# Reordering the start of the AdaLN block: modulation weight loads, gate-row products and the SBUF overlay of the setup tensors

A Trainium2 kernel in raw Bass, reviewed for correctness before it was run.

## The reference

~~~python
import numpy as np
import jax
import jax.numpy as jnp
def _softmax(x, axis=-1):
    return jax.nn.softmax(x, axis=axis)
def _gelu(x):
    return jax.nn.gelu(x, approximate=True)
def _silu(x):
    return jax.nn.silu(x)
def _sigmoid(x):
    return jax.nn.sigmoid(x)
def _layernorm(x, axis=-1, eps=1e-05):
    m = jnp.mean(x, axis=axis, keepdims=True)
    v = jnp.var(x, axis=axis, keepdims=True)
    return (x - m) / jnp.sqrt(v + eps)
def _scatter_add(tgt, idx, src, axis=0):
    return tgt.at[idx].add(src)
def _segment_sum(src, seg, n):
    return jax.ops.segment_sum(src, seg, n)
kernel_name = 'mk_adaln_d1_jaxref_r8_4f4051'
def setup_inputs(seed: int=0):
    np.random.seed(seed)
    _w = jnp.asarray
    def _L0_attn_setup():
        import jax, jax.numpy as jnp
        import numpy as np
        DIM = 256
        NUM_HEADS = 16
        HEAD_DIM = DIM // NUM_HEADS
        WINDOW_SIZE = 384
        SCALE = HEAD_DIM ** (-0.5)
        NEG_INF = -1000000000.0
        def _window_mask(q_len: int, kv_len: int) -> jnp.ndarray:
            i = jnp.arange(q_len)[:, None]
            j = jnp.arange(kv_len)[None, :]
            start = jnp.maximum(0, kv_len - WINDOW_SIZE + i)
            allowed = (j >= start) & (j <= i)
            return ~allowed
        key = jax.random.key(seed)
        ks = jax.random.split(key, 6)
        B, N = (2, 256)
        x = jax.random.normal(ks[0], (B, N, DIM), dtype=jnp.float32)
        w_init = 0.02
        Wq = jax.random.normal(ks[1], (DIM, DIM), dtype=jnp.float32) * w_init
        Wk = jax.random.normal(ks[2], (DIM, DIM), dtype=jnp.float32) * w_init
        Wv = jax.random.normal(ks[3], (DIM, DIM), dtype=jnp.float32) * w_init
        Wo = jax.random.normal(ks[4], (DIM, DIM), dtype=jnp.float32) * w_init
        zeros = jnp.zeros((DIM,), dtype=jnp.float32)
        return {'x': x, 'Wq': Wq, 'bq': zeros, 'Wk': Wk, 'bk': zeros, 'Wv': Wv, 'bv': zeros, 'Wo': Wo, 'bo': zeros}
    _L0_attn_in = _L0_attn_setup()
    def _L0_ffn_setup():
        import jax, jax.numpy as jnp
        import numpy as np
        E, TOPK, H, I, NSH = (8, 2, 256, 640, 2)
        B, S = (2, 128)
        key = jax.random.key(seed)
        ks = jax.random.split(key, 8)
        sc = 0.02
        return {'x': jax.random.normal(ks[0], (B, S, H), dtype=jnp.float32), 'w_router': jax.random.normal(ks[1], (E, H), dtype=jnp.float32), 'wg': jax.random.normal(ks[2], (E, I, H), dtype=jnp.float32) * sc, 'wu': jax.random.normal(ks[3], (E, I, H), dtype=jnp.float32) * sc, 'wd': jax.random.normal(ks[4], (E, H, I), dtype=jnp.float32) * sc, 'sg': jax.random.normal(ks[5], (NSH, I, H), dtype=jnp.float32) * sc, 'su': jax.random.normal(ks[6], (NSH, I, H), dtype=jnp.float32) * sc, 'sd': jax.random.normal(ks[7], (NSH, H, I), dtype=jnp.float32) * sc}
    _L0_ffn_in = _L0_ffn_setup()
    _L0_c = _w((lambda *s: np.random.randn(*s).astype(np.float32) * 0.05)(4, 256))
    _L0_wmod = _w((lambda *s: np.random.randn(*s).astype(np.float32) * 0.05)(256, 6 * 256) * 256 ** (-0.5))
    _d = {'L0_attn_x': _L0_attn_in['x'], 'L0_attn_Wq': _L0_attn_in['Wq'], 'L0_attn_bq': _L0_attn_in['bq'], 'L0_attn_Wk': _L0_attn_in['Wk'], 'L0_attn_bk': _L0_attn_in['bk'], 'L0_attn_Wv': _L0_attn_in['Wv'], 'L0_attn_bv': _L0_attn_in['bv'], 'L0_attn_Wo': _L0_attn_in['Wo'], 'L0_attn_bo': _L0_attn_in['bo'], 'L0_ffn_w_router': _L0_ffn_in['w_router'], 'L0_ffn_wg': _L0_ffn_in['wg'], 'L0_ffn_wu': _L0_ffn_in['wu'], 'L0_ffn_wd': _L0_ffn_in['wd'], 'L0_ffn_sg': _L0_ffn_in['sg'], 'L0_ffn_su': _L0_ffn_in['su'], 'L0_ffn_sd': _L0_ffn_in['sd'], 'L0_c': _L0_c, 'L0_wmod': _L0_wmod}
    _x0 = _d['L0_attn_x']
    _d['L0_attn_x'] = jax.random.normal(jax.random.fold_in(jax.random.key(seed), 1), (4, 256, 256), dtype=_x0.dtype)
    del _x0
    return _d
def reference(L0_attn_x, L0_attn_Wq, L0_attn_bq, L0_attn_Wk, L0_attn_bk, L0_attn_Wv, L0_attn_bv, L0_attn_Wo, L0_attn_bo, L0_ffn_w_router, L0_ffn_wg, L0_ffn_wu, L0_ffn_wd, L0_ffn_sg, L0_ffn_su, L0_ffn_sd, L0_c, L0_wmod):
    def _L0_attn_ref(x, Wq, bq, Wk, bk, Wv, bv, Wo, bo):
        import jax, jax.numpy as jnp
        import numpy as np
        DIM = 256
        NUM_HEADS = 16
        HEAD_DIM = DIM // NUM_HEADS
        WINDOW_SIZE = 384
        SCALE = HEAD_DIM ** (-0.5)
        NEG_INF = -1000000000.0
        def _window_mask(q_len: int, kv_len: int) -> jnp.ndarray:
            i = jnp.arange(q_len)[:, None]
            j = jnp.arange(kv_len)[None, :]
            start = jnp.maximum(0, kv_len - WINDOW_SIZE + i)
            allowed = (j >= start) & (j <= i)
            return ~allowed
        B, N, C = x.shape
        H, D = (NUM_HEADS, HEAD_DIM)
        q = (x @ Wq.T + bq).reshape(B, N, H, D).transpose(0, 2, 1, 3)
        k = (x @ Wk.T + bk).reshape(B, N, H, D).transpose(0, 2, 1, 3)
        v = (x @ Wv.T + bv).reshape(B, N, H, D).transpose(0, 2, 1, 3)
        scores = jnp.einsum('bhqd,bhkd->bhqk', q, k) * SCALE
        mask = _window_mask(N, N)
        scores = jnp.where(mask[None, None], NEG_INF, scores)
        attn = jax.nn.softmax(scores, axis=-1)
        out = jnp.einsum('bhqk,bhkd->bhqd', attn, v)
        out = out.transpose(0, 2, 1, 3).reshape(B, N, C)
        return out @ Wo.T + bo
    def _L0_ffn_ref(x, w_router, wg, wu, wd, sg, su, sd):
        import jax, jax.numpy as jnp
        import numpy as np
        E, TOPK, H, I, NSH = (8, 2, 256, 640, 2)
        B, S = (2, 128)
        b, s, h = x.shape
        xt = x.reshape(-1, h)
        T = xt.shape[0]
        logits = jnp.einsum('th,eh->te', xt.astype(jnp.float32), w_router.astype(jnp.float32))
        scores = jax.nn.sigmoid(logits)
        topk_w, topk_i = jax.lax.top_k(scores, TOPK)
        topk_w = topk_w / jnp.sum(topk_w, axis=-1, keepdims=True)
        comb = jnp.zeros((T, E), dtype=xt.dtype)
        comb = comb.at[jnp.arange(T)[:, None], topk_i].add(topk_w.astype(xt.dtype))
        gate = jax.nn.silu(jnp.einsum('th,eih->tei', xt, wg))
        up = jnp.einsum('th,eih->tei', xt, wu)
        expert_out = jnp.einsum('tei,ehi->teh', gate * up, wd)
        out = jnp.einsum('te,teh->th', comb, expert_out)
        sgate = jax.nn.silu(jnp.einsum('th,jih->tji', xt, sg))
        sup = jnp.einsum('th,jih->tji', xt, su)
        out = out + jnp.einsum('tji,jhi->th', sgate * sup, sd)
        return out.reshape(b, s, h)
    x = L0_attn_x
    mod = (_silu(L0_c) @ L0_wmod).reshape(L0_c.shape[0], 6, 1, -1)
    sa, ca, ga, sb, cb, gb = (mod[:, 0], mod[:, 1], mod[:, 2], mod[:, 3], mod[:, 4], mod[:, 5])
    ga = (2 * (ga >= 0) - 1) * jnp.maximum(jnp.abs(ga), 0.25)
    gb = (2 * (gb >= 0) - 1) * jnp.maximum(jnp.abs(gb), 0.25)
    h = _layernorm(x, axis=-1) * (1 + ca) + sa
    x = x + ga * _L0_attn_ref(h, L0_attn_Wq, L0_attn_bq, L0_attn_Wk, L0_attn_bk, L0_attn_Wv, L0_attn_bv, L0_attn_Wo, L0_attn_bo)
    h = _layernorm(x, axis=-1) * (1 + cb) + sb
    x = x + gb * _L0_ffn_ref(h, L0_ffn_w_router, L0_ffn_wg, L0_ffn_wu, L0_ffn_wd, L0_ffn_sg, L0_ffn_su, L0_ffn_sd)
    return x
_drawn_inputs = setup_inputs
def setup_inputs(seed=0):
    import zlib
    import numpy as np
    out = dict(_drawn_inputs(seed))
    spreads = {'L0_attn_bq': (0.0, 0.8),
     'L0_attn_bk': (0.0, 0.8),
     'L0_attn_bv': (0.0, 0.8),
     'L0_attn_bo': (0.0, 0.331)}
    factors = {'L0_attn_Wq': 8.0,
     'L0_attn_Wk': 8.0,
     'L0_attn_Wv': 8.0,
     'L0_attn_Wo': 6.371,
     'L0_ffn_w_router': 8.0,
     'L0_ffn_wg': 8.0,
     'L0_ffn_wu': 8.0,
     'L0_ffn_wd': 8.0,
     'L0_ffn_sg': 6.048,
     'L0_ffn_su': 5.98,
     'L0_ffn_sd': 5.981}
    for name, (base, spread) in spreads.items():
        noise = np.random.default_rng([zlib.crc32(name.encode()), seed]).standard_normal(out[name].shape)
        drawn = base * np.exp(spread * noise) if base else spread * noise
        out[name] = jnp.asarray(drawn.astype(out[name].dtype))
    for name, factor in factors.items():
        out[name] = (out[name] * factor).astype(out[name].dtype)
    return out
~~~

## The kernel before

This version passed the check below.

Parts that the change does not touch are left out, as marked.

~~~python
import concourse.bass as bass
from concourse import mybir
from contextlib import ExitStack
B, N, C = 4, 256, 256
H, D = 16, 16
P = 128
T = B * N
NT = T // P
TB = N // P
KC = C // P
GH = 4
G = H // GH
E, NSH, I = 8, 2, 640
IT = I // P
TC = 512
NCH = T // TC
SCALE = float(D) ** -0.5
NEG_INF = -1.0e9
EPS = 1e-5
SA, CA, GA, SB, CB, GB = range(6)
WC = 2 * KC * P + C
TOPK = 2
SW = 2 * P
STEPS = TOPK * T // SW + E - 1
LATE_FROM = 3
SHARED_AT = (E - 1, E - 3)
UN = 2 * B
HD = D + 1
VS = (H - 1) * HD + P
STR = P // GH
FLOOR = -3.0e38
EXP_MAX = 87.0
def adaln_block_kernel(nc, x, c_t, wmod, wqk, bqk, low_rows, wv, bv, wo, bo, wr, experts, shared, out):
# ... lines 34 to 37 left out
    ALU = mybir.AluOpType
    ACT = mybir.ActivationFunctionType
    AX = mybir.AxisListType
    ds = bass.ds
    x_tiles = x.rearrange("(n p) c -> p n c", p=P)
    out_tiles = out.rearrange("(n p) c -> p n c", p=P)
    ctx = ExitStack()
    with ctx:
        def sb(name, shape, dt=fp32, where=ctx):
            return where.enter_context(nc.sbuf_tensor(name, shape, dt))
        def sem(name):
            return ctx.enter_context(nc.semaphore(name))
        ident = sb("ident", [P, P])
        x_sb = sb("x_sb", [P, NT, C])
        gb_b = sb("gb_b", [P, B, C])
        stats = sb("stats", [P, NT, 6])
        mv = sb("mv", [P, NT, 2])
        var_eps = sb("var_eps", [P, NT])
        rstd = sb("rstd", [P, NT])
        half = sb("half", [P, TB])
        cand = sb("cand", [P, NT, E])
        thr = sb("thr", [P, E, T // SW])
        before = sb("before", [P, E, E])
        step_no = sb("step_no", [1, STEPS, E])
        upper = sb("upper", [P, P], bf16)
        ones = sb("ones", [P, P], bf16)
        wr_hi = sb("wr_hi", [P, KC, P], f32r)
        wr_lo = sb("wr_lo", [P, KC, P], f32r)
        xg = sb("xg", [P, TB, C])
        a5 = ExitStack()
        xt_hi, xt_lo = ([sb("xt_" + part, [P, KC, SW], f32r, where=a5)] for part in ("hi", "lo"))
        a5.close()
        lg_t = sb("lg_t", [E, T])
        rt = {n: sb("r_" + n, [P, NT, E]) for n in ("z", "e", "p", "s", "eq1", "t1", "m1", "s2", "eq2", "t2", "m2", "slot", "u1", "u2")}
        rv = {n: sb("r_" + n, [P, NT]) for n in ("v1", "i1", "v2", "i2", "den", "rden", "c1", "c2", "f1", "f2")}
        chosen = sb("chosen", [P, NT, E], bf16)
# ... lines 74 to 94 left out
        y_shared = sb("y_shared", [P, NT, C], where=a3)
        xt_hi.append(sb("xt_hi_odd", [P, KC, SW], f32r, where=a3))
        xt_lo.append(sb("xt_lo_odd", [P, KC, SW], f32r, where=a3))
        a3.close()
        h_hi = sb("h_hi", [P, KC, T], f32r)
        h_lo = sb("h_lo", [P, KC, T], f32r)
        a1 = ExitStack()
        bv_b = sb("bv_b", [P, C], where=a1)
        wqk_raw = sb("wqk_raw", [P, G, 2 * KC * P], where=a1)
        bqk_sb = sb("bqk_sb", [P, 3, G], where=a1)
        low_sb = sb("low_sb", [P, 1], where=a1)
        mask = sb("mask", [P, 3 * P], where=a1)
        zeros = sb("zeros", [P, C], where=a1)
        wqk_hi = sb("wqk_hi", [P, 2 * KC * P], f32r, where=a1)
        wqk_lo = sb("wqk_lo", [P, 2 * KC * P], f32r, where=a1)
        q_sub = sb("q_sub", [P, T], f32r, where=a1)
        q_st = sb("q_st", [P, T], f32r, where=a1)
        k_parts = sb("k_parts", [P, 2, T], f32r, where=a1)
        kd = sb("kd", [P, 2, GH, T], f32r, where=a1)
        SR, TR = 4, 2
        a0 = ExitStack()
        mod_sb = sb("mod_sb", [P, 2, KC, B], where=a0)
        wmod_sb = sb("wmod_sb", [P, KC, 6 * C], where=a0)
        ct_sb = sb("ct_sb", [P, KC, B], where=a0)
        sc_sb = sb("sc_sb", [P, KC, B], where=a0)
        wr_sb = sb("wr_sb", [P, KC, P], where=a0)
        wv_raw = sb("wv_raw", [P, KC, C], where=a0)
        wv_hi = sb("wv_hi", [P, KC, C], f32r, where=a0)
        wv_lo = sb("wv_lo", [P, KC, C], f32r, where=a0)
        rows = sb("rows", [B, 2, C], where=a0)
        gate_abs = sb("gate_abs", [B, 2, C], where=a0)
        gate_sign = sb("gate_sign", [B, 2, C], where=a0)
        a0.close()
        p_sb = sb("p_sb", [P, SR, 6 * P], where=a1)
        rmax = sb("rmax", [P, SR, 4], where=a1)
        nmax = sb("nmax", [P, SR, 4], where=a1)
        p_t = sb("p_t", [P, TR, 6 * P], where=a1)
        rsum = sb("rsum", [P, TR, 4], where=a1)
        late_from = nc.sbuf_bytes_remaining
        attn = sb("attn", [P, NT, C], where=a1)
        a8 = ExitStack()
        rows_fin = sb("rows_fin", [B, 4, C], where=a8)
        a8.close()
        h_mean = sb("h_mean", [P, 2, TB, C], where=a1)
        y_gated = sb("y_gated", [P, 2, TB, C], where=a1)
# ... lines 140 to 148 left out
        wo_lo = sb("wo_lo", [P, KC, C], f32r, where=a1)
        bo_b = sb("bo_b", [P, C], where=a1)
        v_from = nc.sbuf_bytes_remaining
        v_sb = sb("v_sb", [P, NT, VS], where=a1)
# ... lines 153 to 168 left out
        ps = ctx.enter_context(nc.psum_tensor("ps", [P, 8, 512], fp32))
# ... lines 170 to 276 left out
        UE = NCH * IT
        QB = (0, 2 * P)
        slots_x = nc.dram_tensor("slots_x", (STEPS * SW, C), fp32).ap()
        slots_y = nc.dram_tensor("slots_y", (STEPS * SW, C), fp32).ap()
        rows_dram = nc.dram_tensor("rows_dram", (B, 4, C), fp32).ap()
        block = ctx.enter_context(nc.Block())
        def load_expert(sp, e):
            sp.dma_start(w_raw[:, e, :, :], experts[e].rearrange("p (i w) -> p i w", w=WC)).then_inc(s_we[e], 16)
        def load_shared(sp, j):
            sp.dma_start(w_raw[:, SHARED_AT[j], :, :], shared[j].rearrange("p (i w) -> p i w", w=WC)).then_inc(s_ws[j], 16)
        def step_of(dram, k):
            return dram[ds(k * SW, SW), :].rearrange("(t p) c -> p t c", p=P)
        @block.sync
        def _(sp):
            def load_x(b):
                sp.dma_start(x_sb[:, TB * b:TB * b + TB, :], x_tiles[:, TB * b:TB * b + TB, :]).then_inc(s_xload[b], 16)
            sp.sem_inc(s_yst, 16)
            load_x(0)
            load_x(1)
            sp.dma_start(wqk_raw[:, 0, :], wqk[:, 0, :]).then_inc(s_wqkl[0], 16)
            load_x(2)
            load_x(3)
            sp.dma_start(wv_raw[:, :, :], wv).then_inc(s_wvl, 16)
            sp.dma_start(wqk_raw[:, 1:G, :], wqk[:, 1:G, :]).then_inc(s_wqkl[1], 16)
            sp.dma_start(wo_raw[:, :, :], wo).then_inc(s_wol, 16)
            sp.wait_ge(s_kdz, 2)
            def k_to_strips(g):
                for ch in range(NCH):
                    sp.wait_ge(s_k, g * NCH + ch + 1)
                    for r in range(GH):
                        rows_r, tok = slice(STR * r, STR * r + STR), slice(ch * TC, (ch + 1) * TC)
                        sp.dma_start(kd[rows_r, :, r, tok].bitcast(fp32), k_parts[rows_r, :, tok].bitcast(fp32)).then_inc(s_kd[ch], 16)
            slots_by_row = slots_x.rearrange("(p r) c -> p r c", p=P)
            third = STEPS * SW // P // (G - 1)
            sp.wait_ge(s_zeros, 1)
            with sp.Fori(0, G - 1) as g:
                k_to_strips(g)
                sp.dma_start(slots_by_row[:, ds(g * third, third), :],
                             zeros[:, :].unsqueeze(1).to_broadcast([P, third, C])).then_inc(s_zero, 16)
# ... lines 316 to 355 left out
        def inverse_deviation(pool, k):
            t = slice(TB * (k % B), TB * (k % B) + TB)
            pool.wait_ge(s_mv, TB * (k + 1))
            pool.tensor_scalar(var_eps[:, t], mv[:, t, 1], EPS, None, ALU.add).then_inc(s_pstep, 1)
            pool.wait_ge(s_pstep, 4 + k if k < B else 7 + k)
            pool.tensor_tensor(rstd[:, t], var_eps[:, t], half[:, :], ALU.pow).then_inc(s_rstd, 1)
        @block.gpsimd
        def _(pool):
            pool.memset(ident[:, :], 0.0).then_inc(s_pstep, 1)
            pool.memset(mask[:, :], 0.0).then_inc(s_pstep, 1)
            pool.memset(half[:, :], -0.5).then_inc(s_pstep, 1)
            pool.memset(zeros[:, :], 0.0).then_inc(s_zeros, 1)
            pool.wait_ge(s_pstep, 3)
# ... lines 369 to 382 left out
            pool.memset(ones[:, :], 1.0).then_inc(s_const, 1)
            pool.wait_ge(s_wrs, 1)
            pool.tensor_tensor(wr_lo[:, :, :], wr_sb[:, :, :], wr_hi[:, :, :].bitcast(fp32), ALU.subtract).then_inc(s_wrs, 1)
            pool.wait_ge(s_wos, 1)
            pool.tensor_tensor(wo_lo[:, :, :], wo_raw[:, :, :], wo_hi[:, :, :].bitcast(fp32), ALU.subtract).then_inc(s_wos, 1)
# ... lines 388 to 398 left out
            pool.affine_select(out=upper[:, :], in_=upper[:, :], compare_op=ALU.is_ge, fill=0.0,
                               base=-1, pattern=[[1, P]], channel_multiplier=-1).then_inc(s_const, 1)
            pool.wait_ge(s_gstep, 7)
            pool.dma_start(rows_dram, rows_fin[:, :, :]).then_inc(s_rows, 16)
            pool.wait_ge(s_rows, 16)
            for i, dst in enumerate((ga_b, gb_b, sb_b, cb_b)):
                pool.dma_start(dst[:, :, :], rows_dram[:, i, :].partition_broadcast(P)).then_inc(s_gb, 16)
            pool.wait_ge(s_gb, 16 * 4)
            pool.wait_ge(s_small, 16 * 5)
            pool.tensor_tensor(y_gated.rearrange("p a t c -> p (a t) c"), ga_b[:, :, :],
                               bo_b[:, :].unsqueeze(1).to_broadcast([P, B, C]), ALU.mult).then_inc(s_xb, 1)
            pool.wait_ge(s_xb, 1)
            pool.wait_ge(s_xn, NT)
            for b in range(B):
                pool.tensor_tensor(x_sb[:, TB * b:TB * b + TB, :], x_sb[:, TB * b:TB * b + TB, :],
                                   y_gated.rearrange("p a t c -> p (a t) c")[:, b:b + 1, :].to_broadcast([P, TB, C]),
                                   ALU.add).then_inc(s_xb, 1)
            for b in range(B):
                inverse_deviation(pool, B + b)
# ... lines 418 to 424 left out
            for n in range(NT):
                for j in range(TOPK):
                    pool.indirect_dma_start(slots_x[:, :], bass.IndirectOffsetOnAxis(ap=slot_i[j][:, n:n + 1], axis=0),
                                            h_tok[:, n, :], None).then_inc(s_scat, 16)
            pool.wait_ge(s_sh, 2)
            for n in range(NT):
                pool.tensor_tensor(y_shared[:, n, :], y_shared[:, n, :], gb_b[:, n // TB, :], ALU.mult).then_inc(s_shg, 1)
            for n in range(NT):
                pool.wait_ge(s_shg, n + 1)
                pool.tensor_tensor(x_sb[:, n, :], x_sb[:, n, :], y_shared[:, n, :], ALU.add).then_inc(s_x3, 1)
            pool.wait_ge(s_steps, 2)
            full_steps = pool.value_load(step_i[0:1, STEPS:STEPS + 1], min_val=1, max_val=STEPS)
# ... lines 437 to 450 left out
        def ln_norm(dve, k):
            dve.wait_ge(s_rstd, k + 1)
            for t in range(TB):
                n = TB * (k % B) + t
# ... lines 455 to 469 left out
        def ln_full(dve, k):
# ... lines 471 to 474 left out
            for c in range(KC):
                dve.tensor_scalar(h_full[:, k % 2, c, :], ps[:, 6 + k % 2, c * N:(c + 1) * N],
                                  mod_sb[:, 1, c, b:b + 1], mod_sb[:, 0, c, b:b + 1],
                                  ALU.mult, ALU.add).then_inc(s_hful, 1)
        def ln_low(dve, k):
            b = k % B
            dve.wait_ge(s_hhi, k + 1)
            dve.tensor_tensor(h_lo[:, :, b * N:(b + 1) * N], h_full[:, k % 2, :, :],
                              h_hi[:, :, b * N:(b + 1) * N].bitcast(fp32), ALU.subtract).then_inc(s_hlo, 1)
        def products(pe, dst, pairs, start=True, stop=True, skip=False):
            for j, (a, m) in enumerate(pairs):
                last = pe.matmul(dst, a, m, start=start and j == 0, stop=stop and j == len(pairs) - 1,
# ... lines 487 to 490 left out
        LG_AT, RK_AT = 3, 8
        OUT_CHANNELS, OUT_PROJECT = {3: 0, 5: 1}, {4: 0, 6: 1}
        OUT_BANKS = ((7, 7), (7, 7), (4, 6), (5, 7))
        def attention_to_channels(pe, b):
            pe.wait_ge(s_at, 1 + (G - 1) * UN + UN // B * (b + 1))
            if b == 0:
                pe.wait_ge(s_q, G * NCH)
            if b == 1:
                pe.wait_ge(s_yg, b)
# ... lines 500 to 530 left out
        LEAD = 3
        def split_tile(u):
            e, i = divmod(u - (IT + 2), UE)
            return (e + 1, i) if e >= 0 and i < (IT if e == 0 else LEAD) else None
        def next_weights(e, eid, i):
            if e == 1:
                return w_raw[:, SHARED_AT[1], i, :]
            return w_raw[:, ds(eid, 1), i, :].rearrange("p a w -> p (a w)")
        PROJ_K, PROJ_Q = {1: 0, 5: 1}, {2: 0, 6: 1}
        PROJ_BANK = 7
        FIRST_BANKS = ((5, 4), (7, 6))
        @block.tensor
        def _(pe):
            pe.wait_ge(s_sc, 1)
            pe.wait_ge(s_wmod[0], 16)
            for i, m in enumerate((SA, CA)):
                for c in range(KC):
                    col = m * C + c * P
                    o = (i * KC + c) * B
                    last = products(pe, ps[:, 0, o:o + B],
                                    [(wmod_sb[:, k, col:col + P], sc_sb[:, k, :]) for k in range(KC)])
            last.then_inc(s_modp, 1)
            pe.wait_ge(s_ident, 1)
            for b in range(B):
                ln_transpose(pe, b)
            def rows_by_batch():
                pe.wait_ge(s_wmod[1], 16)
                pe.wait_ge(s_mod, 2)
                for i, m in enumerate((GA, GB, SB, CB)):
                    last = products(pe, ps[0:B, i // 2, (i % 2) * C:(i % 2 + 1) * C],
                                    [(sc_sb[:, k, :], wmod_sb[:, k, m * C:(m + 1) * C]) for k in range(KC)])
                last.then_inc(s_modp, 1)
            def value_products(b):
                pe.wait_ge(s_hlo, b + 1)
                if b >= 2:
                    pe.wait_ge(s_v, b - 1)
                for t in range(TB):
                    tok = slice((TB * b + t) * P, (TB * b + t + 1) * P)
                    pairs = []
                    for k in range(KC):
                        pairs += three(h_hi[:, k, tok], h_lo[:, k, tok], wv_hi[:, k, :], wv_lo[:, k, :])
                    last = products(pe, ps[:, 2 + b % 2, t * C:(t + 1) * C], pairs)
                last.then_inc(s_vp, 1)
            def project(m, g, ch, bank, done):
                tok = slice(ch * TC, (ch + 1) * TC)
                pairs = []
                for k in range(KC):
                    w = slice((m * KC + k) * P, (m * KC + k + 1) * P)
                    pairs += three(wqk_hi[:, w], wqk_lo[:, w], h_hi[:, k, tok], h_lo[:, k, tok])
                products(pe, ps[:, bank, :], pairs).then_inc(done, 1)
            def project_k(g, ch, bank):
                pe.wait_ge(s_wqks, g + 1)
                pe.wait_ge(s_q, g * NCH + ch)
                project(1, g, ch, bank, s_projk)
            def project_q(g, ch, bank):
                pe.wait_ge(s_k, g * NCH + ch + 1)
                project(0, g, ch, bank, s_projq)
            def scores(g, u):
                b, pair = u // 2, u % 2
                if u % (UN // NCH) == 0:
                    ch = u // (UN // NCH)
                    pe.wait_ge(s_q, g * NCH + ch + 1)
                    pe.wait_ge(s_kd[ch], (g + 1) * GH * 16)
                if not (isinstance(g, int) and g * UN + u < 2):
# ... lines 595 to 635 left out
                    if u in OUT_PROJECT and last:
                        project_out(pe, OUT_PROJECT[u])
                    if u in PROJ_K and not last:
                        project_k(g + 1, PROJ_K[u], PROJ_BANK)
                    if u in PROJ_Q and not last:
                        project_q(g + 1, PROJ_Q[u], PROJ_BANK)
            pe.wait_ge(s_wqks, 1)
            for ch in range(NCH):
                pe.wait_ge(s_hlo, (ch + 1) * TC // N)
                project(1, 0, ch, FIRST_BANKS[ch][0], s_projk)
                project(0, 0, ch, FIRST_BANKS[ch][1], s_projq)
                if ch == 0:
                    pe.wait_ge(s_wvs, 2)
                for b in range(ch * TC // N, (ch + 1) * TC // N):
                    value_products(b)
            rows_by_batch()
            pe.wait_ge(s_gstep, 3)
            for u in range(3):
                scores(0, u)
                if u == 0:
                    pe.wait_ge(s_v, B)
            transposes(0, 0)
            with pe.Fori(0, G - 1) as g:
                group(g)
            pe.wait_ge(s_wos, 2)
            group(G - 1, last=True)
            pe.wait_ge(s_at, 1 + G * UN)
            for b in range(2, B):
                attention_to_channels(pe, b)
            project_out(pe, 2)
            tokens_to_channels(pe, 0)
            project_out(pe, 3)
            tokens_to_channels(pe, 1)
            tokens_to_channels(pe, 2)
            def router(ch):
                pe.wait_ge(s_h2l, (ch + 1) * TC // N)
                tok = slice(ch * TC, (ch + 1) * TC)
                pairs = []
                for k in range(KC):
                    pairs += three(wr_hi[:, k, :], wr_lo[:, k, :], h_hi[:, k, tok], h_lo[:, k, tok])
                products(pe, ps[:, 4 + ch, :], pairs).then_inc(s_lg, 1)
            pe.wait_ge(s_wrs, 2)
            router(0)
            tokens_to_channels(pe, 3)
            def gate_up(u):
                ch, i = u // IT % NCH, u % IT
                if u % UE < IT:
                    pe.wait_ge(s_wlo, u // UE * IT + i + 1)
# ... lines 684 to 772 left out
            for i in range(LEAD):
                if i == 1:
                    down(NSH * UE - 1)
                step_gate_up(0, i, 0)
            pe.wait_ge(s_sh, 2)
            with pe.Fori(0, STEPS // 2) as pair:
                for odd in range(2):
                    k = pair * 2 + odd
                    step_tokens(k + 1, 7)
                    step_products(k, odd)
            step_products(STEPS - 1, 0, last=True)
        @block.scalar
        def _(act):
            act.sem_inc(s_yo, 2)
            act.dma_start(ct_sb[:, :, :], c_t).then_inc(s_ct, 16)
            act.dma_start(wmod_sb[:, :, 0:2 * C], wmod[:, :, 0:2 * C]).then_inc(s_wmod[0], 16)
            act.dma_start(bqk_sb[:, :, :], bqk).then_inc(s_small, 16)
            act.dma_start(low_sb[:, :], low_rows).then_inc(s_small, 16)
            act.dma_start(bv_b[:, :], bv.partition_broadcast(P)).then_inc(s_small, 16)
            act.dma_start(bo_b[:, :], bo.partition_broadcast(P)).then_inc(s_small, 16)
            act.dma_start(wmod_sb[:, :, 2 * C:6 * C], wmod[:, :, 2 * C:6 * C]).then_inc(s_wmod[1], 16)
            act.dma_start(wr_sb[:, :, :], wr).then_inc(s_small, 16)
            act.wait_ge(s_ct, 16)
            act.activation(sc_sb[:, :, :], ct_sb[:, :, :], ACT.Silu).then_inc(s_sc, 1)
            act.wait_ge(s_wqkl[0], 16)
            act.activation(wqk_hi[:, :], wqk_raw[:, 0, :], ACT.Copy).then_inc(s_wqkh, 1)
            for b in range(B):
                if b == 2:
                    act.wait_ge(s_wvl, 16)
                    act.activation(wv_hi[:, :, :], wv_raw[:, :, :], ACT.Copy).then_inc(s_wvs, 1)
                ln_high(act, b)
            def group_weights_high(g):
                act.wait_ge(s_projq, g * NCH)
                act.sem_inc(s_own, 1)
                act.activation(wqk_hi[:, :], wqk_raw[:, ds(g, 1), :].rearrange("p a w -> p (a w)"),
                               ACT.Copy).then_inc(s_wqkh, 1)
            def k_high(g, ch, bank, first=False):
                tok = slice(ch * TC, (ch + 1) * TC)
                act.wait_ge(s_projk, g * NCH + ch + 1)
                if not first:
                    act.wait_ge(s_kd[ch], g * GH * 16)
                act.sem_inc(s_own, 1)
                act.activation(k_parts[:, 0, tok], ps[:, bank, :], ACT.Identity, bias=bqk_sb[:, 2, ds(g, 1)]).then_inc(s_khi, 1)
            def q_high(g, ch, bank, first=False):
                tok = slice(ch * TC, (ch + 1) * TC)
                act.wait_ge(s_projq, g * NCH + ch + 1)
                if not first:
                    act.wait_ge(s_q, g * NCH + ch + 1 - NCH)
                act.sem_inc(s_own, 1)
                act.activation(q_sub[:, tok], ps[:, bank, :], ACT.Identity,
                               scale=low_sb[:, 0:1], bias=bqk_sb[:, 1, ds(g, 1)]).then_inc(s_qsub, 1)
            def exps(g, u):
                act.wait_ge(s_nm, g * UN + u + 1)
# ... lines 826 to 831 left out
                last.then_inc(s_exp, 1)
            def weights_out(g, u):
                act.wait_ge(s_t, g * UN + u + 1)
                act.activation(p_t[:, u % TR, 0:3 * P], ps[:, 4, 0:3 * P], ACT.Copy).then_inc(s_pta, 1)
            def group(g, last=False):
                for u in range(UN):
# ... lines 838 to 848 left out
                    if not (last and over):
                        weights_out(g + over, ahead)
                    if u in OUT_CHANNELS and last:
                        attention_high(OUT_CHANNELS[u])
            def attention_high(b):
                act.wait_ge(s_ot, b + 1)
                if b >= 2:
                    act.wait_ge(s_y, b - 1)
                act.activation(ot_hi[:, b % 2, :], ps[:, OUT_BANKS[b][0], :], ACT.Copy).then_inc(s_oth, 1)
            act.wait_ge(s_small, 16 * 5)
            for ch in range(NCH):
                k_high(0, ch, FIRST_BANKS[ch][0], first=True)
                q_high(0, ch, FIRST_BANKS[ch][1], first=True)
            act.activation(wr_hi[:, :, :], wr_sb[:, :, :], ACT.Copy).then_inc(s_wrs, 1)
            act.wait_ge(s_wol, 16)
            act.activation(wo_hi[:, :, :], wo_raw[:, :, :], ACT.Copy).then_inc(s_wos, 1)
            act.wait_ge(s_wqkl[1], 16)
            act.wait_ge(s_wrs, 2)
            exps(0, 0)
            weights_out(0, 0)
            exps(0, 1)
            with act.Fori(0, G - 1) as g:
                group(g)
            group(G - 1, last=True)
            for b in range(2, B):
                attention_high(b)
            def shared_high(i):
                act.activation(w_hi[:, i, :], w_raw[:, SHARED_AT[0], i, :], ACT.Copy).then_inc(s_wh, 1)
            act.wait_ge(s_ws[0], 16)
            for b in range(B):
                shared_high(b)
                channels_high(act, b)
            for i in range(B, IT):
# ... lines 882 to 886 left out
            for u in range(NSH * UE):
                if u == LG_AT:
                    act.wait_ge(s_rz, 1)
                    act.activation(rt["e"][:, :, :], rt["z"][:, :, :], ACT.Exp).then_inc(s_re, 1)
                act.wait_ge(s_gu, u + 1)
                if u >= 2:
# ... lines 893 to 911 left out
                if u == 0:
                    act.wait_ge(s_lg, NCH)
                    act.activation(lg_t[:, :], ps[0:E, 4:6, :].rearrange("p a w -> p (a w)"), ACT.Copy).then_inc(s_lgt, 1)
            act.wait_ge(s_dn, NSH * UE)
# ... lines 916 to 950 left out
        def _(dve):
            dve.sem_inc(s_at, 1)
            steps = {}
            def step(ins, s):
                steps[s.name] = steps.get(s.name, 0) + 1
                ins.then_inc(s, 1)
                dve.wait_ge(s, steps[s.name])
            def modulation():
                dve.wait_ge(s_modp, 1)
                half_cols = KC * B
                flat = mod_sb[:, :, :, :].rearrange("p a c b -> p (a c b)")
                dve.tensor_copy(flat[:, 0:half_cols], ps[:, 0, 0:half_cols]).then_inc(s_mod, 1)
                dve.tensor_scalar(flat[:, half_cols:2 * half_cols], ps[:, 0, half_cols:2 * half_cols], 1.0, None,
                                  ALU.add).then_inc(s_mod, 1)
                dve.wait_ge(s_mod, 2)
            def rows_out():
                dve.wait_ge(s_modp, 2)
                dve.tensor_copy(rows[:, 0:2, :], ps[0:B, 0, :].rearrange("b (i c) -> b i c", c=C)).then_inc(s_gstep, 1)
                dve.tensor_copy(rows_fin[:, 2, :], ps[0:B, 1, 0:C]).then_inc(s_gstep, 1)
                dve.tensor_scalar(rows_fin[:, 3, :], ps[0:B, 1, C:2 * C], 1.0, None, ALU.add).then_inc(s_gstep, 1)
            def gates():
                dve.wait_ge(s_gstep, 3)
                dve.scalar_tensor_tensor(out=gate_abs[:, :, :], in0=rows[:, 0:2, :], scalar=-1.0, in1=rows[:, 0:2, :],
                                         op0=ALU.mult, op1=ALU.max).then_inc(s_gstep, 1)
                dve.tensor_scalar(gate_sign[:, :, :], rows[:, 0:2, :], 0.0, 2.0, ALU.is_ge, ALU.mult).then_inc(s_gstep, 1)
                dve.wait_ge(s_gstep, 5)
                dve.tensor_scalar(gate_sign[:, :, :], gate_sign[:, :, :], 1.0, None, ALU.subtract).then_inc(s_gstep, 1)
                dve.wait_ge(s_gstep, 6)
                dve.scalar_tensor_tensor(out=rows_fin[:, 0:2, :], in0=gate_abs[:, :, :], scalar=0.25, in1=gate_sign[:, :, :],
                                         op0=ALU.max, op1=ALU.mult).then_inc(s_gstep, 1)
                dve.wait_ge(s_gstep, 7)
            for b in range(B):
                dve.wait_ge(s_xload[b], 16)
                ln_stats(dve, b)
                if b >= 1:
                    ln_norm(dve, b - 1)
                if b == 1:
                    modulation()
                if b == 2:
                    dve.wait_ge(s_wqkh, 1)
                    dve.tensor_tensor(wqk_lo[:, :], wqk_raw[:, 0, :], wqk_hi[:, :].bitcast(fp32), ALU.subtract).then_inc(s_wqks, 1)
                    ln_full(dve, 0)
            ln_full(dve, 1)
            ln_low(dve, 0)
            ln_norm(dve, B - 1)
            ln_low(dve, 1)
            ln_full(dve, 2)
            dve.wait_ge(s_wvs, 1)
            dve.tensor_tensor(wv_lo[:, :, :], wv_raw[:, :, :], wv_hi[:, :, :].bitcast(fp32), ALU.subtract).then_inc(s_wvs, 1)
            ln_full(dve, 3)
            ln_low(dve, 2)
            ln_low(dve, 3)
            def group_weights_low(g):
                dve.wait_ge(s_wqkh, g + 1)
                dve.tensor_tensor(wqk_lo[:, :], wqk_raw[:, ds(g, 1), :].rearrange("p a w -> p (a w)"),
                                  wqk_hi[:, :].bitcast(fp32), ALU.subtract).then_inc(s_wqks, 1)
            def k_low(g, ch, bank):
                tok = slice(ch * TC, (ch + 1) * TC)
                dve.wait_ge(s_khi, g * NCH + ch + 1)
                dve.scalar_tensor_tensor(out=k_parts[:, 1, tok], in0=ps[:, bank, :], scalar=bqk_sb[:, 2, ds(g, 1)],
                                         in1=k_parts[:, 0, tok].bitcast(fp32), op0=ALU.add, op1=ALU.subtract).then_inc(s_k, 1)
            def q_strips(g, ch, bank):
                tok = slice(ch * TC, (ch + 1) * TC)
                dve.wait_ge(s_qsub, g * NCH + ch + 1)
                dve.scalar_tensor_tensor(out=q_st[:, tok], in0=ps[:, bank, :], scalar=bqk_sb[:, 0, ds(g, 1)],
                                         in1=q_sub[:, tok].bitcast(fp32), op0=ALU.add, op1=ALU.subtract).then_inc(s_q, 1)
            def masked(g, u):
                pair = u % 2
# ... lines 1019 to 1029 left out
                dve.wait_ge(s_ttr, g * UN + u + 1)
                dve.tensor_scalar(nmax[:, u % SR, :], rmax[:, u % SR, :], -SCALE, None, ALU.mult).then_inc(s_nm, 1)
            def weights_out(g, u):
                dve.wait_ge(s_t, g * UN + u + 1)
                dve.tensor_copy(p_t[:, u % TR, 3 * P:6 * P], ps[:, 5, 0:3 * P]).then_inc(s_ptv, 1)
# ... lines 1035 to 1056 left out
            def residual(b):
                dve.wait_ge(s_yg, b + 1)
                tiles = slice(TB * b, TB * b + TB)
                dve.tensor_tensor(x_sb[:, tiles, :], x_sb[:, tiles, :], y_gated[:, b % 2, :, :], ALU.add).then_inc(s_x2, 1)
                dve.wait_ge(s_x2, b + 1)
                ln_stats(dve, B + b)
            def modulated(b):
                dve.wait_ge(s_mv, TB * (B + b + 1))
                for t in range(TB):
                    n = TB * b + t
                    dve.scalar_tensor_tensor(out=h_mean[:, b % 2, t, :], in0=x_sb[:, n, :], scalar=mv[:, n, 0:1],
                                             in1=cb_b[:, b, :], op0=ALU.subtract, op1=ALU.mult).then_inc(s_hstep, 1)
                dve.wait_ge(s_rstd, B + b + 1)
                for t in range(TB):
                    n = TB * b + t
                    dve.wait_ge(s_hstep, n + 1)
                    dve.scalar_tensor_tensor(out=h_tok[:, n, :], in0=h_mean[:, b % 2, t, :], scalar=rstd[:, n:n + 1],
                                             in1=sb_b[:, b, :], op0=ALU.mult, op1=ALU.add).then_inc(s_htok, 1)
            def group(g, last=False):
                for u in range(UN):
# ... lines 1077 to 1097 left out
            def values_out(b):
                dve.wait_ge(s_vp, b + 1)
                for t in range(TB):
                    last = dve.tensor_tensor(v_sb[:, TB * b + t, 0:H * HD].rearrange("p (h d) -> p h d", d=HD)[:, :, 0:D],
                                             ps[:, 2 + b % 2, t * C:(t + 1) * C].rearrange("p (h d) -> p h d", d=D),
                                             bv_b[:, :].rearrange("p (h d) -> p h d", d=D), ALU.add)
                last.then_inc(s_v, 1)
            for ch in range(NCH):
                if ch == 0:
                    dve.wait_ge(s_small, 16 * 5)
                k_low(0, ch, FIRST_BANKS[ch][0])
                q_strips(0, ch, FIRST_BANKS[ch][1])
                if ch == 0:
                    dve.wait_ge(s_const, 4)
                for b in range(ch * TC // N, (ch + 1) * TC // N):
                    values_out(b)
            rows_out()
            for u in range(3):
                masked(0, u)
            gates()
            dve.wait_ge(s_wrs, 2)
            weights_out(0, 0)
            with dve.Fori(0, G - 1) as g:
                group(g)
            group(G - 1, last=True)
            attention_low(2)
            modulated(0)
            attention_low(3)
            gated(2)
            residual(2)
            modulated(1)
            gated(3)
            channels_low(dve, 0)
            residual(3)
            modulated(2)
            channels_low(dve, 1)
            modulated(3)
            channels_low(dve, 2)
            channels_low(dve, 3)
            R = s_rstep
            wide = lambda v: v.unsqueeze(2).to_broadcast([P, NT, E])
            def sigmoid():
                dve.wait_ge(s_re, 1)
                step(dve.tensor_scalar(rt["p"][:, :, :], rt["e"][:, :, :], 1.0, None, ALU.add), R)
                step(dve.reciprocal(rt["s"][:, :, :], rt["p"][:, :, :]), R)
            def largest(src, j):
# ... lines 1144 to 1148 left out
            def second():
                step(dve.scalar_tensor_tensor(out=rt["s2"][:, :, :], in0=rt["m1"][:, :, :], scalar=-2.0,
                                              in1=rt["s"][:, :, :], op0=ALU.mult, op1=ALU.add), R)
                largest(rt["s2"], "2")
                dve.tensor_tensor(chosen[:, :, :], rt["m1"][:, :, :], rt["m2"][:, :, :], ALU.add).then_inc(s_rk_in, 1)
            def weights():
                step(dve.tensor_tensor(rv["den"][:, :], rv["v1"][:, :], rv["v2"][:, :], ALU.add), R)
# ... lines 1156 to 1255 left out
            for k in range(B + 2):
                if k < B:
                    for n in range(TB * k, TB * k + TB):
                        dve.wait_ge(s_c1, n + 1)
                        dve.scalar_tensor_tensor(out=mix[:, n, :], in0=y_in[:, n, 1, :], scalar=rv["c2"][:, n:n + 1],
                                                 in1=y_in[:, n, 0, :], op0=ALU.mult, op1=ALU.add).then_inc(s_c2, 1)
                if 0 <= k - 1 < B:
                    tiles = slice(TB * (k - 1), TB * k)
# ... lines 1264 to 1266 left out
                if 0 <= k - 2:
                    tiles = slice(TB * (k - 2), TB * (k - 1))
                    dve.wait_ge(s_c3, k - 1)
                    dve.tensor_tensor(x_sb[:, tiles, :], x_sb[:, tiles, :], mix[:, tiles, :], ALU.add).then_inc(s_res, 1)
def kernel(**inputs):
    import numpy as np
# ... lines 1273 to 1283 left out
    low = np.tile(np.repeat(np.array([0.0, 1.0], np.float32), D), GH)
# ... lines 1285 to 1305 left out
    args = [nc.dram_tensor(k, v.shape, mybir.dt.from_np(v.dtype), kind="ExternalInput").ap() for k, v in arrays.items()]
    out = nc.dram_tensor("out_x", (T, C), mybir.dt.float32, kind="ExternalOutput").ap()
# ... lines 1308 to 1311 left out
~~~

## The change

The change takes the per-batch gate and shift rows off the path to the first attention scores. `wmod` is split into a part needed at once and a part loaded later. Most small loads move from the ACT queue to the SP queue, and the row products run between the second and third score units in PSUM banks 6 and 7. The setup tensors are reordered so that those the first score units overwrite are already dead, and a tiny `Exp` brings the activation table in early.

~~~diff
--- before.py
+++ after.py
@@ -54,8 +54,9 @@
         mv = sb("mv", [P, NT, 2])
         var_eps = sb("var_eps", [P, NT])
         rstd = sb("rstd", [P, NT])
         half = sb("half", [P, TB])
+        exp_half = sb("exp_half", [P, TB])
         cand = sb("cand", [P, NT, E])
         thr = sb("thr", [P, E, T // SW])
         before = sb("before", [P, E, E])
         step_no = sb("step_no", [1, STEPS, E])
@@ -112,16 +113,17 @@
         k_parts = sb("k_parts", [P, 2, T], f32r, where=a1)
         kd = sb("kd", [P, 2, GH, T], f32r, where=a1)
         SR, TR = 4, 2
         a0 = ExitStack()
-        mod_sb = sb("mod_sb", [P, 2, KC, B], where=a0)
-        wmod_sb = sb("wmod_sb", [P, KC, 6 * C], where=a0)
-        ct_sb = sb("ct_sb", [P, KC, B], where=a0)
-        sc_sb = sb("sc_sb", [P, KC, B], where=a0)
         wr_sb = sb("wr_sb", [P, KC, P], where=a0)
         wv_raw = sb("wv_raw", [P, KC, C], where=a0)
         wv_hi = sb("wv_hi", [P, KC, C], f32r, where=a0)
         wv_lo = sb("wv_lo", [P, KC, C], f32r, where=a0)
+        wmod_sb = [sb("wmod_first", [P, KC, 2 * C], where=a0)]
+        mod_sb = sb("mod_sb", [P, 2, KC, B], where=a0)
+        ct_sb = sb("ct_sb", [P, KC, B], where=a0)
+        sc_sb = sb("sc_sb", [P, KC, B], where=a0)
+        wmod_sb.append(sb("wmod_rest", [P, KC, 4 * C], where=a0))
         rows = sb("rows", [B, 2, C], where=a0)
         gate_abs = sb("gate_abs", [B, 2, C], where=a0)
         gate_sign = sb("gate_sign", [B, 2, C], where=a0)
         a0.close()
@@ -295,9 +297,15 @@
             load_x(1)
             sp.dma_start(wqk_raw[:, 0, :], wqk[:, 0, :]).then_inc(s_wqkl[0], 16)
             load_x(2)
             load_x(3)
+            sp.dma_start(bqk_sb[:, :, :], bqk).then_inc(s_small, 16)
+            sp.dma_start(low_sb[:, :], low_rows).then_inc(s_small, 16)
             sp.dma_start(wv_raw[:, :, :], wv).then_inc(s_wvl, 16)
+            sp.dma_start(bv_b[:, :], bv.partition_broadcast(P)).then_inc(s_small, 16)
+            sp.dma_start(bo_b[:, :], bo.partition_broadcast(P)).then_inc(s_small, 16)
+            sp.dma_start(wr_sb[:, :, :], wr).then_inc(s_small, 16)
+            sp.dma_start(wmod_sb[1][:, :, :], wmod[:, :, 2 * C:6 * C]).then_inc(s_wmod[1], 16)
             sp.dma_start(wqk_raw[:, 1:G, :], wqk[:, 1:G, :]).then_inc(s_wqkl[1], 16)
             sp.dma_start(wo_raw[:, :, :], wo).then_inc(s_wol, 16)
             sp.wait_ge(s_kdz, 2)
             def k_to_strips(g):
@@ -547,19 +555,20 @@
                 for c in range(KC):
                     col = m * C + c * P
                     o = (i * KC + c) * B
                     last = products(pe, ps[:, 0, o:o + B],
-                                    [(wmod_sb[:, k, col:col + P], sc_sb[:, k, :]) for k in range(KC)])
+                                    [(wmod_sb[0][:, k, col:col + P], sc_sb[:, k, :]) for k in range(KC)])
             last.then_inc(s_modp, 1)
             pe.wait_ge(s_ident, 1)
             for b in range(B):
                 ln_transpose(pe, b)
             def rows_by_batch():
                 pe.wait_ge(s_wmod[1], 16)
-                pe.wait_ge(s_mod, 2)
+                pe.wait_ge(s_q, NCH)
                 for i, m in enumerate((GA, GB, SB, CB)):
-                    last = products(pe, ps[0:B, i // 2, (i % 2) * C:(i % 2 + 1) * C],
-                                    [(sc_sb[:, k, :], wmod_sb[:, k, m * C:(m + 1) * C]) for k in range(KC)])
+                    cols = slice((m - GA) * C, (m - GA + 1) * C)
+                    last = products(pe, ps[0:B, 6 + i // 2, (i % 2) * C:(i % 2 + 1) * C],
+                                    [(sc_sb[:, k, :], wmod_sb[1][:, k, cols]) for k in range(KC)])
                 last.then_inc(s_modp, 1)
             def value_products(b):
                 pe.wait_ge(s_hlo, b + 1)
                 if b >= 2:
@@ -647,15 +656,16 @@
                 if ch == 0:
                     pe.wait_ge(s_wvs, 2)
                 for b in range(ch * TC // N, (ch + 1) * TC // N):
                     value_products(b)
-            rows_by_batch()
-            pe.wait_ge(s_gstep, 3)
             for u in range(3):
                 scores(0, u)
                 if u == 0:
                     pe.wait_ge(s_v, B)
+                if u == 1:
+                    rows_by_batch()
             transposes(0, 0)
+            pe.wait_ge(s_gstep, 3)
             with pe.Fori(0, G - 1) as g:
                 group(g)
             pe.wait_ge(s_wos, 2)
             group(G - 1, last=True)
@@ -784,15 +794,9 @@
         @block.scalar
         def _(act):
             act.sem_inc(s_yo, 2)
             act.dma_start(ct_sb[:, :, :], c_t).then_inc(s_ct, 16)
-            act.dma_start(wmod_sb[:, :, 0:2 * C], wmod[:, :, 0:2 * C]).then_inc(s_wmod[0], 16)
-            act.dma_start(bqk_sb[:, :, :], bqk).then_inc(s_small, 16)
-            act.dma_start(low_sb[:, :], low_rows).then_inc(s_small, 16)
-            act.dma_start(bv_b[:, :], bv.partition_broadcast(P)).then_inc(s_small, 16)
-            act.dma_start(bo_b[:, :], bo.partition_broadcast(P)).then_inc(s_small, 16)
-            act.dma_start(wmod_sb[:, :, 2 * C:6 * C], wmod[:, :, 2 * C:6 * C]).then_inc(s_wmod[1], 16)
-            act.dma_start(wr_sb[:, :, :], wr).then_inc(s_small, 16)
+            act.dma_start(wmod_sb[0][:, :, :], wmod[:, :, 0:2 * C]).then_inc(s_wmod[0], 16)
             act.wait_ge(s_ct, 16)
             act.activation(sc_sb[:, :, :], ct_sb[:, :, :], ACT.Silu).then_inc(s_sc, 1)
             act.wait_ge(s_wqkl[0], 16)
             act.activation(wqk_hi[:, :], wqk_raw[:, 0, :], ACT.Copy).then_inc(s_wqkh, 1)
@@ -862,9 +866,10 @@
             act.activation(wr_hi[:, :, :], wr_sb[:, :, :], ACT.Copy).then_inc(s_wrs, 1)
             act.wait_ge(s_wol, 16)
             act.activation(wo_hi[:, :, :], wo_raw[:, :, :], ACT.Copy).then_inc(s_wos, 1)
             act.wait_ge(s_wqkl[1], 16)
-            act.wait_ge(s_wrs, 2)
+            act.wait_ge(s_rstd, 1)
+            act.activation(exp_half[:, :], half[:, :], ACT.Exp).then_inc(s_own, 1)
             exps(0, 0)
             weights_out(0, 0)
             exps(0, 1)
             with act.Fori(0, G - 1) as g:
@@ -964,11 +969,11 @@
                                   ALU.add).then_inc(s_mod, 1)
                 dve.wait_ge(s_mod, 2)
             def rows_out():
                 dve.wait_ge(s_modp, 2)
-                dve.tensor_copy(rows[:, 0:2, :], ps[0:B, 0, :].rearrange("b (i c) -> b i c", c=C)).then_inc(s_gstep, 1)
-                dve.tensor_copy(rows_fin[:, 2, :], ps[0:B, 1, 0:C]).then_inc(s_gstep, 1)
-                dve.tensor_scalar(rows_fin[:, 3, :], ps[0:B, 1, C:2 * C], 1.0, None, ALU.add).then_inc(s_gstep, 1)
+                dve.tensor_copy(rows[:, 0:2, :], ps[0:B, 6, :].rearrange("b (i c) -> b i c", c=C)).then_inc(s_gstep, 1)
+                dve.tensor_copy(rows_fin[:, 2, :], ps[0:B, 7, 0:C]).then_inc(s_gstep, 1)
+                dve.tensor_scalar(rows_fin[:, 3, :], ps[0:B, 7, C:2 * C], 1.0, None, ALU.add).then_inc(s_gstep, 1)
             def gates():
                 dve.wait_ge(s_gstep, 3)
                 dve.scalar_tensor_tensor(out=gate_abs[:, :, :], in0=rows[:, 0:2, :], scalar=-1.0, in1=rows[:, 0:2, :],
                                          op0=ALU.mult, op1=ALU.max).then_inc(s_gstep, 1)
@@ -983,11 +988,10 @@
                 dve.wait_ge(s_xload[b], 16)
                 ln_stats(dve, b)
                 if b >= 1:
                     ln_norm(dve, b - 1)
-                if b == 1:
+                if b == 2:
                     modulation()
-                if b == 2:
                     dve.wait_ge(s_wqkh, 1)
                     dve.tensor_tensor(wqk_lo[:, :], wqk_raw[:, 0, :], wqk_hi[:, :].bitcast(fp32), ALU.subtract).then_inc(s_wqks, 1)
                     ln_full(dve, 0)
             ln_full(dve, 1)
@@ -1110,14 +1114,15 @@
                 if ch == 0:
                     dve.wait_ge(s_const, 4)
                 for b in range(ch * TC // N, (ch + 1) * TC // N):
                     values_out(b)
-            rows_out()
+            dve.wait_ge(s_wrs, 2)
             for u in range(3):
                 masked(0, u)
+                if u == 1:
+                    rows_out()
+            weights_out(0, 0)
             gates()
-            dve.wait_ge(s_wrs, 2)
-            weights_out(0, 0)
             with dve.Fori(0, G - 1) as g:
                 group(g)
             group(G - 1, last=True)
             attention_low(2)
~~~

## The check

The check is the build for the chip, then a run in the instruction-level simulator with its race detector on. The run must end, and the outputs must be finite and agree with the reference within bounds. The ways it can end:

A. it passes
B. a data race: two accesses to the same memory (SBUF, PSUM or DRAM) that nothing orders, a PSUM bank conflict among them
C. a semaphore race: a wait that different increments can meet, or an increment or clear that is not ordered with a wait and can change what the wait sees
D. deadlock or hang: instructions wait on each other for ever, whether the build finds the cycle, the simulator stops, or the run times out
E. NaN or inf turns up in an output or on the way
F. wrong values: finite, but they differ from the reference by more than the check allows
G. a read of memory that was never written or still holds another tile's data, or an access out of bounds
H. the build refuses the kernel: no space, an operand or instruction that the hardware rules do not allow, or a check of the builder such as low-precision accumulation
I. the chip stops the program with an error

## The review, before the run

**SBUF overlay, the main risk.** The `a0` tensors are freed, and `p_sb`, `rmax`, `nmax`, `p_t`, `rsum` and `attn` are then allocated over the same bytes. Bytes per partition from the start of `a0`, new order:

- `wr_sb` 0–1024, `wv_raw` –3072, `wv_hi` –5120, `wv_lo` –7168, `wmod_first` –11264.
- `mod_sb` –11328, `ct_sb` –11360, `sc_sb` –11392, `wmod_rest` 11392–19584.
- `rows`, `gate_abs` and `gate_sign` up to 25728.

The overlay:

- `p_sb` 0–12288, with four slots of 3072.
- `rmax` 12288–12352, `nmax` 12352–12416.
- `p_t` –18560, `rsum` –18592, `attn` –26784.

Slots 0 to 2 of `p_sb` end at 9216, so the first three units miss `sc_sb` and `wmod_rest`. What they cover is dead by then:

- `wr_sb`: the moved `dve.wait_ge(s_wrs, 2)` closes it.
- `wv_*`: DVE has waited for `s_wvs` and for every `s_vp` in `values_out`.
- `wmod_first`: `modulation()` waited for `s_modp`.

`rmax` and `nmax` are different, because both lie inside `wmod_rest`, at its bytes 896–1023. That is k = 0, columns 224–255 of the GA block.

`masked(0, 0)` ends with `dve.tensor_scalar(nmax[:, u % SR, :], rmax[:, u % SR, :], ...)`, so it fills `rmax` slot 0 and writes `nmax` slot 0. `masked(0, 1)` does the same for slot 1. Both now stand before `rows_out()`, which holds the only DVE wait for the row products, `dve.wait_ge(s_modp, 2)`.

On PE, `rows_by_batch()` reads `wmod_sb[1]` after `scores(0, 1)`. Its waits are `s_wmod[1]` and `s_q >= NCH`. Neither orders it against `masked(0, 0)`, which needs only `scores(0, 0)`. The DVE write and the PE read are therefore free in both directions.

DVE has no wait on `s_wmod[1]` either. The old code was safe here: `rows_out()` preceded every `masked`, and PE waited for `s_gstep` 3 before any score.

If the race goes the wrong way, GA columns 224–231 and 240–247 are computed from row maxima, which are finite and wrong. The race detector should report first.

**The rest of the overlay.** `p_t` also covers `wmod_rest`, but both `weights_out(0, 0)` calls wait for `s_t`. `transposes(0, 0)` follows the row products on PE, and the Trainium skill's TensorE page says matmuls complete in program order. Slot 3 of `p_sb` and `attn` are first written in the groups, after `rows_out` and `gates`.

**PSUM.** Banks 6 and 7 held the chunk-1 projections from `FIRST_BANKS`. `s_q >= 2` means `q_strips(0, 1)`, and everything before it on DVE and ACT, has read them. PE waits for `s_gstep` 3 before `group`, so the rows are read before reuse. Bank 0 is safe without the old `s_mod` wait: DVE waits for `s_mod` 2 itself before the `s_q` increments that PE needs.

**Counts.** `s_small` still receives five loads (bqk, low, bv, bo, wr) against `16 * 5`. `s_modp` reaches 2, `s_gstep` reaches 7, and `s_wrs` reaches 2, as before. The shown code has no wait on `s_own`.

**Progress.** DVE stops at `rows_out` after two units. PE reaches the row products after two scores and needs only loads and `s_q`. `scores(0, 2)` needs work on unit 0, which DVE can finish. No cycle was found.

**Other points.** `exp_half` reads `half` behind `s_rstd` 1, and exp(-0.5) is finite. It holds 8 bytes per partition. The slices `(m - GA) * C` match the split load `2 * C:6 * C`. Moving `modulation()` to b = 2 still puts it before `ln_full(dve, 0)`.

**Least trusted place:** `rmax` and `nmax` over `wmod_rest` while `rows_by_batch` is pending.

A 5%, B 85%, C 1%, D 2%, E 1%, F 4%, G 1%, H 1%, I 0%.

Forecast: B

## The result

The version read memory that it had not written, or went out of bounds.

~~~text
RuntimeError: Attempt to read data for sbuf tensor wmod_rest (id: 96) accessed memory that's potentially conflicting with
  - rmax (line 47, 
~~~

## The repair

A later version passed the same check. Against the failing version:

~~~diff
--- before.py
+++ after.py
@@ -107,35 +107,35 @@
         mask = sb("mask", [P, 3 * P], where=a1)
         zeros = sb("zeros", [P, C], where=a1)
         wqk_hi = sb("wqk_hi", [P, 2 * KC * P], f32r, where=a1)
         wqk_lo = sb("wqk_lo", [P, 2 * KC * P], f32r, where=a1)
         q_sub = sb("q_sub", [P, T], f32r, where=a1)
         q_st = sb("q_st", [P, T], f32r, where=a1)
         k_parts = sb("k_parts", [P, 2, T], f32r, where=a1)
         kd = sb("kd", [P, 2, GH, T], f32r, where=a1)
         SR, TR = 4, 2
+        rmax = sb("rmax", [P, SR, 4], where=a1)
+        nmax = sb("nmax", [P, SR, 4], where=a1)
         a0 = ExitStack()
         wr_sb = sb("wr_sb", [P, KC, P], where=a0)
         wv_raw = sb("wv_raw", [P, KC, C], where=a0)
         wv_hi = sb("wv_hi", [P, KC, C], f32r, where=a0)
         wv_lo = sb("wv_lo", [P, KC, C], f32r, where=a0)
         wmod_sb = [sb("wmod_first", [P, KC, 2 * C], where=a0)]
         mod_sb = sb("mod_sb", [P, 2, KC, B], where=a0)
         ct_sb = sb("ct_sb", [P, KC, B], where=a0)
         sc_sb = sb("sc_sb", [P, KC, B], where=a0)
         wmod_sb.append(sb("wmod_rest", [P, KC, 4 * C], where=a0))
         rows = sb("rows", [B, 2, C], where=a0)
         gate_abs = sb("gate_abs", [B, 2, C], where=a0)
         gate_sign = sb("gate_sign", [B, 2, C], where=a0)
         a0.close()
         p_sb = sb("p_sb", [P, SR, 6 * P], where=a1)
-        rmax = sb("rmax", [P, SR, 4], where=a1)
-        nmax = sb("nmax", [P, SR, 4], where=a1)
         p_t = sb("p_t", [P, TR, 6 * P], where=a1)
         rsum = sb("rsum", [P, TR, 4], where=a1)
         late_from = nc.sbuf_bytes_remaining
         attn = sb("attn", [P, NT, C], where=a1)
         a8 = ExitStack()
         rows_fin = sb("rows_fin", [B, 4, C], where=a8)
         a8.close()
         h_mean = sb("h_mean", [P, 2, TB, C], where=a1)
         y_gated = sb("y_gated", [P, 2, TB, C], where=a1)
~~~

## Which parts matter

Each of these was run through the same check:

- only the part of the repair at lines 116 to 116 (from `a0 = ExitStack()`) of the failing version: was refused by the build ("ValueError: Tensor name 'rmax' already used (TensorDebugInfo(tensor_name='rmax', format='NHC', shape=VecI64([128, 4, 4]))) /   line 1315, in kernel: adaln_block_kernel(nc, *args, out) /   line 133, in adaln_block_kernel: rmax = sb("rmax", [P, SR, 4], where=a1)")

## Why

**The fault.** `rmax` and `nmax` were allocated over bytes that `rows_by_batch()` still had to read. The `a0` tensors are released by `a0.close()`, and `p_sb`, `rmax`, `nmax`, `p_t` and `rsum` are then placed over them.

Counted in bytes per partition from the start of `a0`, the tensors up to `sc_sb` end at 11392, so `wmod_rest` occupies 11392–19584. `p_sb` occupies 0–12288, `rmax` 12288–12352 and `nmax` 12352–12416. `rmax` therefore lies on bytes 896–959 of `wmod_rest`, which are elements 224–239 of its k = 0 row, in the GA block. `nmax` lies on elements 240–255.

**Why the old code was safe.** By the same count, `rmax` also lay on `wmod_sb` before the change. There `rows_by_batch()` ran before any score, and PE then waited on `pe.wait_ge(s_gstep, 3)`. The change moved the row products after `scores(0, 1)` and moved that wait after `transposes(0, 0)`.

**The order of events.**

1. PE runs `scores(0, 0)`, then waits on `pe.wait_ge(s_v, B)`. That value means DVE has finished all four `values_out`.
2. DVE's next work is the `s_wrs` wait and `masked(0, 0)`, which, as far as it is printed, waits for nothing past the first score unit. By its `nmax` line, slot 0 of `rmax` has been written.
3. PE meanwhile runs `scores(0, 1)` and then `rows_by_batch()`. Its waits, `s_wmod[1]` and `s_q` at `NCH`, hold nothing back on behalf of `masked`.
4. The row products read `wmod_sb[1]`, whose bytes 896–959 now belong to `rmax`. The simulator stops with "Attempt to read data for sbuf tensor wmod_rest (id: 96) accessed memory that's potentially conflicting with" `rmax`.

Had the read come first, the later DVE write would have been an unordered overwrite instead.

**The repair.** It is one move: the two `sb` lines for `rmax` and `nmax` go above `a0 = ExitStack()`, and their old copies are deleted. Both tensors then share no byte with any `a0` tensor. That cures the fault, because `masked(0, 0)` and `masked(0, 1)` no longer write `rmax` and `nmax` into `wmod_rest`.

`p_sb` still starts where the `a0` tensors start. `p_t` and `rsum` still cover `wmod_rest`, and that version passes.

The run of one part decides nothing about the fault. The added lines without the deletions were refused because "Tensor name 'rmax' already used", so additions and deletions belong together. Moving only one of the two tensors would leave the other at 12288, still inside `wmod_rest`; not run.

Nothing else in the repair changes. The new `exp_half`, the SP loads, the row banks 6 and 7 and the place of `modulation()` stay as they were.

**Not settled.** The message is cut off after `rmax`. It does not name the reading instruction or say whether `nmax` was listed too. `rows_by_batch()` is the only reader of `wmod_sb[1]` in the printed code. The part of `masked` that writes `rmax` is left out above. No run prints event times.

## On a chip

By the code, it would do harm on a chip whenever `masked(0, 0)` or `masked(0, 1)` writes after the load of `wmod_rest` and before the row products read: some GA columns would be computed from row maxima, finite and wrong, with no error shown to stop them. The Trainium skill's architecture overview says that engines run in parallel and that unsynchronised access to the same memory is a real hazard. Which order a chip would take is not shown.

## The review in hindsight

The review named the cause: `rmax` and `nmax` inside `wmod_rest`, with `rows_by_batch()` pending. Its byte offsets agree with the tensor pair in the message. It chose B, and the result is G.

The step that went wrong is "The race detector should report first." It followed from "The DVE write and the PE read are therefore free in both directions", which is true of the semaphores but does not say which order a run would take.

The code gave a likely order. `pe.wait_ge(s_v, B)` stands before `scores(0, 1)`, so when PE passes it DVE has, in the printed code, nothing left before `masked(0, 0)` but the `s_wrs` wait and the end of `scores(0, 0)`. PE still has a whole score unit to issue before the row products. With the write first, the read meets bytes that belong to another tensor, and that check fired in the run. G was given 1%.

One smaller gap: `rsum`, at 18560–18592, also lies in `wmod_rest`, and the review's account of the remaining overlay does not mention it. The repaired version keeps that overlap and passes.

## What to carry to other kernels

When a consumer is moved later in a kernel that overlays tensors by hand, list every tensor that shares bytes with its operands, small statistics tensors included, and find the wait that now holds back each one's first write. An overlay may have been safe only through the old order of work. When the access left unordered is a read of an overlaid tensor, work out which side is likely to run first: a write that lands first can show up as a read of another tensor's data rather than as a race.
